# A change to a kernel

A Trainium2 kernel in raw Bass. Each change is traced through the code before it is run; then its result is given, and at the end why.

## The inputs

From the reference program:

~~~python
kernel_name = 'mk_decoder_postln_d1_seqx_r4_18b121'
~~~

The reference program's inputs, by name, type and shape:

~~~text
x: float32 [8, 112, 256]
ctx_1024: float32 [8, 375, 256]
mask_Bx1x1xS2_ff0: float32 [8, 1, 1, 375]
L0_attn_W1: float32 [256, 256]
L0_attn_b1: float32 [256]
L0_attn_W2: float32 [256, 256]
L0_attn_b2: float32 [256]
L0_attn_W3: float32 [256, 256]
L0_attn_b3: float32 [256]
L0_attn_W4: float32 [256, 256]
L0_attn_b4: float32 [256]
L0_xattn_cq_w: float32 [256, 256]
L0_xattn_cq_b: float32 [256]
L0_xattn_ck_w: float32 [256, 256]
L0_xattn_ck_b: float32 [256]
L0_xattn_cv_w: float32 [256, 256]
L0_xattn_cv_b: float32 [256]
L0_xattn_co_w: float32 [256, 256]
L0_xattn_co_b: float32 [256]
L0_xattn_co_g: float32 [256]
L0_xattn_co_be: float32 [256]
L0_xattn_sq_w: float32 [256, 256]
L0_xattn_sq_b: float32 [256]
L0_xattn_sk_w: float32 [256, 256]
L0_xattn_sk_b: float32 [256]
L0_xattn_sv_w: float32 [256, 256]
L0_xattn_sv_b: float32 [256]
L0_xattn_so_w: float32 [256, 256]
L0_xattn_so_b: float32 [256]
L0_xattn_so_g: float32 [256]
L0_xattn_so_be: float32 [256]
L0_xattn_fi_w: float32 [256, 1024]
L0_xattn_fi_b: float32 [1024]
L0_xattn_fo_w: float32 [1024, 256]
L0_xattn_fo_b: float32 [256]
L0_xattn_fo_g: float32 [256]
L0_xattn_fo_be: float32 [256]
L0_ffn_centroids: float32 [8, 256]
L0_ffn_gamma: float32 [8, 256]
L0_ffn_beta: float32 [8, 256]
L0_ffn_W1: float32 [8, 1024, 256]
L0_ffn_b1: float32 [8, 1024]
L0_ffn_W2: float32 [8, 256, 1024]
L0_ffn_b2: float32 [8, 256]
~~~

## The kernel

This version passes the check below. Parts that the changes do not touch are left out, as marked.

~~~python
import numpy as np
import concourse.bass as bass
from concourse import mybir
from contextlib import ExitStack, nullcontext
F32 = mybir.dt.float32
I32 = mybir.dt.int32
U32 = mybir.dt.uint32
ALU = mybir.AluOpType
ACT = mybir.ActivationFunctionType
AX = mybir.AxisListType
B, S, D, KX = 8, 112, 256, 375
H, HD = 16, 16
F, E = 1024, 8
C = D // 128
FC = F // 128
FEED = [((0, 1), 33.08), ((2, 3), 37.09), ((4, 5), 42.73), ((6,), 47.74), ((7,), 51.26)]
FN = max(len(batches) for batches, _ in FEED) * S
KP, KC = 125, 3
HG = 4
NG = H // HG
GROUPS = B * NG
HB = 128 // HD
VW = 3 * D // 2
SUB = 32
SUBS = 128 // SUB
PARTS = (B * S - 128) // SUB
MIXED = PARTS // SUBS
TILES = E + MIXED
MIXED_AT = 7
EXPERT_AT = [t if t < MIXED_AT else t - 1 for t in range(E + 1)]
PW = 3 * D + F
XW = D + 4
ALPHA, TOKEN, MEAN, RSTD = range(D, XW)
NR = 6
RS, RP, RO = 4, 2, 2
EPS = 1e-5
FAR = 4096.0
RT = 4
PIECES = [FC * len(batches) * S // 448 for batches, _ in FEED]
FIRST_PIECE = [sum(PIECES[:q]) for q in range(len(FEED) + 1)]
SELF_AT = 384
COLS = dict(b1=0, b2=2, b3=4, cqb=6, ckb=8, cvb=10, sqb=12, skb=14, svb=16, fib=18, cog=26, cobe=28,
            sog=30, sobe=32, gamma=34, beta=50, moeb1=66, cent=130)
NCOLS = 146
ROWS = ["b4", "cob", "cog", "cobe", "sob", "sog", "sobe", "fob", "fog", "fobe"]
WEIGHTS = ["W1", "W2", "W3", "W4", "cq", "ck", "cv", "co", "sq", "sk", "sv", "so"]
FIRST_START = (-1.72, -1.29, 0.07, 1.77, 8.94, 13.57, 13.99, 19.52)
FIRST = {"aw": -6.4, "aqk": -8.92, "av": -6.28, "as": -8.17, "at": -6.64, "ay": -5.8, "ab": -2.61, "ax": -1.49}
CONTEXT_START = (0.46, 1.73, 7.28, 13.14, 16.14, 19.64, 23.59, 27.64)
CONTEXT = {"ck": (-1.95, -1.57), "cv": (-1.19, 0.57, 1.02)}
LAG = 8
CROSS = {"cq": (-1.05,), "cy": (5.68,), "cb": (6.17,), "cx": (6.89,)}
SCORES = -0.15
HEADS = (-0.11, -0.1, 0.01, 0.14)
CROSS_GROUP = {"ct": (0.78, 1.46, 1.89)}
PAIR = {"cn": 1.85, "sn": 2.57, "pr": 3, "pv": 3.22}
SELF = {"sqk": (-0.5,), "sv": (0.14,), "sy": (6.36,), "sb": (7.3,), "sx": (8.74,)}
SELF_GROUP = {"sm": 0.03, "st": 0.95}
FEED_STAGES = {"f1": -0.72, "f2": 0.64, "zf": 1.68, "zb": 2.85, "zn": 3.69, "zx": 3.42, "sc": 4.73, "rk": 5.96}
PIECE_PACE = (0.13,)
SHIFT = {("zx", 0): 0.03, ("aqk", 0): -0.43, ("aw", 0): -1.13, ("at", 0): 0.09, ("av", 0): 0.46, ("ab", 0): -1.94,
# ... lines 62 to 115 left out
    ("cv", 8): 0.1, ("pv", 15): -0.09, ("zx", 4): -0.23, ("aqk", 6): -1.93, ("sm", 27): 0.39, ("qk", 19): 0.03, ("qk",
    15): -0.03, ("f1", 4): 0.14, ("qk", 39): -0.08, ("ab", 2): 0.37, ("sm", 4): 0.06, ("ay", 3): 0.18, ("cv",
    23): 0.06, ("sm", 10): 0.15, ("ax", 7): 0.02, ("ay", 1): 0.39, ("sm", 14): -0.02, ("cn", 5): 0.68, ("cx",
    4): -0.29, ("cv", 17): -0.48, ("ay", 5): -0.18, ("en", 0): -2.83, ("sm", 7): -0.01, ("ck", 14): -0.14, ("st",
    10): 0.03, ("cn", 8): 0.25, ("pr", 13): -0.15, ("room", 0): -0.35, ("as", 6): 1.45, ("qk", 16): -0.03, ("pv",
    7): 0.04, ("ei", 0): -1.29, ("cx", 2): -0.01, ("qk", 18): 0.02, ("qk", 13): -0.02, ("qk", 26): -0.07, ("rk",
    2): -0.53, ("sv", 0): -0.08, ("as", 3): 0.04, ("ay", 0): -0.02, ("sx", 0): -0.08, ("tot", 0): 0.84, ("pr",
    9): 0.03, ("qk", 8): 0.01, ("cy", 4): -0.04, ("av", 1): -0.02, ("qk", 0): 0.01, ("qk", 23): -0.07, ("sx", 2): 0.28,
    ("qk", 6): 0.02, ("qk", 10): 0.03, ("aqk", 7): -0.23, ("first", 6): 2.72, ("first", 3): 4.89, ("first", 7): -1.57,
    ("first", 5): 0.54, ("first", 1): 2.77, ("qk", 22): 0.03, ("first", 0): -0.5, ("first", 4): 3.69, ("pr", 2): -0.11,
    ("sm", 2): -0.04, ("first", 2): 0.77, ("at", 2): 0.15, ("st", 2): 0.08, ("sm", 15): -0.04}
LATE = 2
WARM = {("sc", 6): 8, ("rk", 6): 6, ("zx", 7): 6, ("ei", 0): 4}
WARM_FIRST = 6
HEAD = {"en": (1.01,), "ei": (-0.03,), "first": (0.66, 0.67, 0.7, 0.73, 0.75, 0.84, 1.06, 2.07), "tot": (0.64,)}
SEND = (41.49, 44.39, 46.98, 50.42, 51.68, 53.69, 57.74, 57.9)
def aqk_of(u):
    return u if u < 2 else u - u % 2
def batches_of_aqk(u):
    return [u] if u < 2 else [u, u + 1]
def steps():
# ... lines 137 to 160 left out
    last = max(at + SHIFT.get((stage, i), 0) for at, stage, i in due if stage == "rk")
# ... lines 162 to 164 left out
    for _, stage, _ in sorted(due, key=lambda d: d[0]):
        count[stage] = count.get(stage, -1) + 1
        order.append((stage, count[stage]))
    order = [step for step in order if step[0] != "aqk" or aqk_of(step[1]) == step[1]]
    order.insert(min(order.index(("rk", B - LATE - 1)) + 1, order.index(("sc", B - LATE))), ("room", 0))
    for early, later in ((("sc", B - LATE - 1), ("room", 0)), (("room", 0), ("sc", B - LATE)), (("en", 0), ("ei", 0)), (("ei", 0), ("first", 0)), (("rk", B - 1), ("tot", 0)),
                         (("f1", FIRST_PIECE[-1] - 1), ("ei", 0)), (("sm", GROUPS - 1), ("ei", 0))):
        assert order.index(early) < order.index(later), (early, later)
    return order
HALVES = C * B + LAG // 2
SETUP = 18
EARLY_PIECES = FIRST_PIECE[next(q for q, (batches, _) in enumerate(FEED) if B - LATE in batches)]
STEPS = steps()
def number(increments):
    count, before = 0, {}
    for stage in STEPS:
        if stage[0] in increments:
            before[stage] = count
            count += increments[stage[0]]
    return before, count
OUT, N_OUT = number(dict(aw=4, aqk=2, av=1, ay=1, ax=1, ck=1, cv=1, cq=1, pv=1, cy=1, cx=1,
                         sqk=2, sv=1, sy=1, sx=1, f2=1, zx=1, sc=1, rk=1, room=1))
PT, _ = number({"as": 1, "at": 1, "ct": 1, "st": 1, "pr": 1, "f1": 1})
COPIED, _ = number({"at": 1, "ct": 1, "st": 1, "pr": 1})
SCORED, _ = number({"qk": 1})
OPENED, N_NORM = number(dict(ay=1, cy=1, sy=1, f2=1, zf=1))
FINISHED, _ = number(dict(ab=1, cb=1, sb=1, zf=1, zb=1))
FINISHES = dict(ay="ab", cy="cb", sy="sb", f2="zf", zf="zb")
PROBS, _ = number({"as": 1, "cm": 1, "sm": HG})
NEGMAX, _ = number({"as": 1, "sm": 1})
RECIPS, _ = number({"cn": 1, "sn": 1})
RESID, _ = number({"as": 1, "ab": 1, "cb": 1, "sb": 1})
HIDDEN, _ = number({"f1": 1})
KEPT, _ = number({"cq": 1})
def decoder_layer(nc, xT, xrow, ctxT, mask, weights, fi, fo, cols, rows, vb, b2rows, expert_rows, moe, x_slots, x_more, out):
    ctx = ExitStack()
    with ctx:
        def sb(name, shape, dt=F32):
            return ctx.enter_context(nc.sbuf_tensor(name, shape, dt))
        def sem(name):
            return ctx.enter_context(nc.semaphore(name))
        MOE_WORDS = E * 2 * C * F
        ARENA = 48834
        arena = sb("arena", [128, ARENA])
        top = [0]
        def take(words):
            top[0] += words
            assert top[0] <= ARENA, top
            return arena[:, top[0] - words:top[0]]
        def ring(words, shape, n=2):
            names, sizes = shape
            return take(n * words).rearrange(f"p (r {' '.join(names)}) -> p r {' '.join(names)}", r=n, **dict(zip(names, sizes)))
# ... lines 217 to 258 left out
        spread = take(len(ROWS) * D).rearrange("p (r d) -> p r d", r=len(ROWS))
        R = {name: spread[0:S, i] for i, name in enumerate(ROWS)}
        row_bias = {"c": v_bias[:, 0], "s": v_bias[:, 1]}
        W = {name: (wA, wC, wS)[i // 4][:, i % 4] for i, name in enumerate(WEIGHTS)}
        moe_w = arena[:, 0:MOE_WORDS].rearrange("p (e w) -> p e w", e=E)
        words = MOE_WORDS // E
        assert first_end >= words and cross_end >= 5 * words and self_end >= MOE_WORDS and E * D <= C * F, (first_end, cross_end, self_end)
        done_T = x3T.rearrange("p c n -> p (c n)")
        xs_early = done_T[:, 0:XW]
        xsn_early = done_T[:, XW:XW + D]
        assert XW + D <= (B - LATE) * S
        def at_late(words, at):
            assert MOE_WORDS + at + words <= ARENA
            return arena[:, MOE_WORDS + at:MOE_WORDS + at + words]
        xsT = at_late(2 * C * 128, 0).rearrange("p (r c s) -> p r c s", r=2, c=C)
        hidT = at_late(2 * F, 512).rearrange("p (r f s) -> p r f s", r=2, f=FC)
        xs = at_late(4 * XW, 2560).rearrange("p (r d) -> p r d", r=4)
        xsn = at_late(2 * D, 3600).rearrange("p (r d) -> p r d", r=2)
        yrow = at_late(2 * D, 4112).rearrange("p (r d) -> p r d", r=2)
        ys = at_late(2 * D, 4624).rearrange("p (r d) -> p r d", r=2)
# ... lines 279 to 286 left out
        xrows = sb("xrows", [128, B, XW])
        x1 = xrows[:, :, 0:D]
        consts = sb("consts", [128, NCOLS])
        ident = sb("ident", [128, 128])
# ... lines 291 to 305 left out
        first = sb("first", [128, B])
# ... lines 307 to 319 left out
        slotf = sb("slotf", [128, B])
# ... lines 321 to 325 left out
        base = sb("base", [128, E])
# ... lines 327 to 333 left out
        tile_token = sb("tile_token", [128, TILES], U32)
        scores = ctx.enter_context(nc.psum_tensor("bank_scores", [128, RS * 512], F32))
        score_bank = [scores[:, b * 512:(b + 1) * 512] for b in range(RS)]
        pt_bank = [ctx.enter_context(nc.psum_tensor(f"bank_pt{i}", [128, 512], F32)) for i in range(RP)]
        out_bank = [ctx.enter_context(nc.psum_tensor(f"bank_out{i}", [128, 512], F32)) for i in range(RO)]
        bank = [*score_bank, *pt_bank, *out_bank]
        total_of = bank[5][:, 384:384 + E]
        def col(name, i=0, p=128):
            return consts[0:p, COLS[name] + i:COLS[name] + i + 1]
        w_first, w_second, w_third, w_cross, w_out, w_self, w_ffn = [sem(n) for n in "w_first w_second w_third w_cross w_out w_self w_ffn".split()]
# ... lines 344 to 346 left out
        setup, setup_dve, pool_setup, biases_added = sem("setup"), sem("setup_dve"), sem("pool_setup"), sem("biases_added")
# ... lines 348 to 353 left out
        (e_chain, p_chain, x5_stats, x5_vareps, x5_rstd, best_ready, best_scaled, exped, alphaed, picked, placed, scattered, totals, more_placed,
         more_scattered, moe_in0, t_normed, t_xT_full, t_xT_ready, t_gained, t_rows_full, t_rows_ready, t_hid_full, t_hid_ready,
         t_y_full, t_based, t_y_added, t_stats, t_rstd, t_y_ready,
         early_in, early_normed, counted) = [sem(n) for n in (
            "e_chain p_chain x5_stats x5_vareps x5_rstd best_ready best_scaled exped alphaed picked placed scattered totals more_placed "
            "more_scattered moe_in0 t_normed t_xT_full t_xT_ready t_gained t_rows_full t_rows_ready t_hid_full t_hid_ready "
            "t_y_full t_based t_y_added t_stats t_rstd t_y_ready "
            "early_in early_normed counted").split()]
        moe_in = [moe_in0] + [sem(f"moe_in{e}") for e in range(1, E)]
        y_sent = (sem("y_sent0"), sem("y_sent1"))
        tile_in = [sem(f"tile_in{i}") for i in range(4)]
# ... lines 365 to 368 left out
        def pt_read(n):
            stage = stage_of_pt[n]
            if stage[0] == "f1":
                return hidden_ready, HIDDEN[stage] + 1
            return (probs_ready, PROBS[stage] + 1) if stage[0] == "as" else (pt_free, COPIED[stage] + 1)
        def scores_read(n, b):
            return [(scores_masked, n * HG + b + 1)] * (n < GROUPS) + [(probs_ready, PROBS["sm", n - LAG] + b + 1) for _ in range(n >= LAG)]
        def pieces(i):
            q = next(q for q in range(len(FEED)) if i < FIRST_PIECE[q + 1])
            batches, per = FEED[q][0], FC // PIECES[q]
            return q, batches, len(batches) * S, range((i - FIRST_PIECE[q]) * per, (i - FIRST_PIECE[q] + 1) * per)
        def all_probs(kind, n):
            return PROBS["cm", n * HG + HG - 1] + 1 if kind == "c" else PROBS["sm", n] + HG
        def halves(i):
            return [(kind, h, at) for kind, h, at in (("c", i, 0), ("s", i - LAG // 2, S)) if 0 <= h < C * B]
        def group(n):
            u, g = divmod(n, NG)
            return u, g, g // 2, g % 2
        def mixed(t):
            return 0 if t == MIXED_AT else t - E if t > E else None
        def tile_rows(t):
            src, n = (x_slots, EXPERT_AT[t]) if mixed(t) is None else (x_more, mixed(t))
            return src[n * 128:(n + 1) * 128, :]
        def parts_used(engine):
            engine.wait_ge(more_placed, 3)
            return engine.value_load(parts_total[0:1, 0:1], min_val=0, max_val=PARTS)
        def when_used(engine, used, t):
            return engine.If(used > SUBS * (t - E)) if t > E else nullcontext()
        @block.sync
        def _(sp):
# ... lines 399 to 435 left out
            for e in range(5, E):
                sp.dma_start(moe_w[:, e], moe[e]).then_inc(moe_in[e], 16)
            sp.wait_ge(scattered, 16 * (B - LATE))
            sp.wait_ge(hidden_ready, EARLY_PIECES)
            sp.dma_start(xs_early, x_slots[0:128, :]).then_inc(early_in, 16)
            sp.wait_ge(out_full, OUT["f2", B - 1] + 1)
            sp.dma_start(b2_sb.rearrange("p e d -> p (e d)"), b2rows.to_broadcast([128, E * D])).then_inc(moe_b2_in, 16)
            sp.wait_ge(out_free, N_OUT)
            sp.wait_ge(scattered, 16 * B)
            used = None
            for t in range(1, TILES):
                if t == MIXED_AT:
                    sp.wait_ge(more_scattered, 16 * B)
                if t == E + 1:
                    used = parts_used(sp)
                with when_used(sp, used, t):
                    if t >= 4:
                        sp.wait_ge(t_stats, t - 3)
                    sp.dma_start(xs[:, t % 4], tile_rows(t)).then_inc(tile_in[t % 4], 16)
            for t in (E - 1, E):
                sp.wait_ge(y_sent[t % 2], 16 * (t // 2 + 1))
        @block.tensor
        def _(pe):
            mm = nc.tensor.matmul
            def out_slot(n):
                if n >= RO:
                    pe.wait_ge(out_free, n - RO + 1)
                return out_bank[n % RO]
            def pt_slot(n):
                if n >= RP:
                    pe.wait_ge(*pt_read(n - RP))
                return pt_bank[n % RP]
            def project_T(slot, w, src):
                dst = out_slot(slot)
                for m in range(C):
                    for k in range(C):
                        last = mm(dst[:, m * S:(m + 1) * S], w[:, k, m * 128:(m + 1) * 128], src[:, k], start=k == 0, stop=k == C - 1)
                last.then_inc(out_full, 1)
            def project_keys(slot, m, src):
                dst = out_slot(slot)
                for k in range(C):
                    last = mm(dst[:, 0:KX], W["ck"][:, k, m * 128:(m + 1) * 128], src[:, k], start=k == 0, stop=k == C - 1)
                last.then_inc(out_full, 1)
            def project_rows(slot, src, w, rows=S):
                dst = out_slot(slot)
                for k in range(C):
                    last = mm(dst[0:rows, 0:D], src[:, k], w[:, k], start=k == 0, stop=k == C - 1)
                last.then_inc(out_full, 1)
            def transposed_rows(slot, src):
                dst = out_slot(slot)
                for m in range(C):
                    last = nc.tensor.transpose(dst[:, m * S:(m + 1) * S], src[:, m * 128:(m + 1) * 128], ident[0:S, 0:S])
                last.then_inc(out_full, 1)
            def first_layer(t, chunks_of=range(FC)):
                w1 = moe_w[:, EXPERT_AT[t], 0:C * F].rearrange("p (c f) -> p c f", c=C)
                for f in chunks_of:
                    for c in range(C):
                        last = mm(bank[2 * (t % 2) + f // 4][:, f % 4 * 128:(f % 4 + 1) * 128],
                                  w1[:, c, f * 128:(f + 1) * 128], xsT[:, t % 2, c], start=c == 0, stop=c == C - 1)
                    if f % 4 == 3:
                        last.then_inc(t_hid_full, 1)
            def second_layer(t):
                w2 = moe_w[:, EXPERT_AT[t], C * F:].rearrange("p (f d) -> p f d", f=FC)
                for f in range(FC):
                    if f % 4 == 0:
                        pe.wait_ge(t_hid_ready, 2 * t + f // 4 + 1)
                    last = mm(bank[6 + t % 2][:, 0:D], hidT[:, t % 2, f], w2[:, f], start=f == 0, stop=f == FC - 1)
                last.then_inc(t_y_full, 1)
            def tile_transposed(j):
                pe.wait_ge(t_normed, j + 1)
                if j >= 2:
                    pe.wait_ge(t_xT_ready, j - 1)
                for c in range(C):
                    last = nc.tensor.transpose(bank[4 + j % 2][:, c * 128:(c + 1) * 128],
                                               xsn[:, j % 2, c * 128:(c + 1) * 128], ident[:, :])
                last.then_inc(t_xT_full, 1)
            pe.wait_ge(setup, 1)
            for n in range(WARM_FIRST):
                mm(bank[0][:, 0:128], ident[:, :], ident[:, :], start=True, stop=True)
            for stage, i in STEPS:
# ... lines 516 to 683 left out
                elif stage == "rk":
                    pe.wait_ge(picked, i + 1)
                    dst = out_slot(slot)
                    if i:
                        mm(dst[0:S, 0:E], ones[0:S, 0:S], chosen[0:S, i - 1], start=True, stop=False)
                    mm(dst[0:S, 0:E], lower[:, :], onehot[0:S, i], start=i == 0, stop=True).then_inc(out_full, 1)
                elif stage == "room":
                    pe.wait_ge(counted, 1)
                    mm(out_slot(slot)[0:1, 0:1], chosen[0:S, B - LATE - 1, 0:1], ones[0:S, 0:1], start=True, stop=True).then_inc(out_full, 1)
                elif stage == "ei":
                    pe.wait_ge(early_normed, 1)
                    pe.wait_ge(probs_ready, PROBS["sm", GROUPS - 1] + HG)
                    for c in range(C):
                        last = nc.tensor.transpose(bank[2 + c][:, 0:128], xsn_early[:, c * 128:(c + 1) * 128], ident[:, :])
                    last.then_inc(t_xT_full, 1)
                elif stage == "tot":
                    pe.wait_ge(hidden_ready, FIRST_PIECE[-1])
                    pe.wait_ge(placed, B)
                    mm(total_of, ones[0:S, :], chosen[0:S, B - 1], start=True, stop=True).then_inc(totals, 1)
                elif stage == "first":
                    if i == 0:
                        pe.wait_ge(moe_in[0], 16)
                        pe.wait_ge(t_xT_ready, 1)
                    first_layer(0, (i,))
                for n in range(WARM.get((stage, i), 0)):
                    if n == 0:
                        pe.wait_ge(probs_ready, PROBS["sm", GROUPS - 1] + HG)
                    mm(bank[0][:, 0:128], ident[:, :], ident[:, :], start=True, stop=True)
            pe.wait_ge(out_free, N_OUT)
            second_layer(0)
            tile_transposed(1)
            used = None
            for t in range(1, TILES):
                m, halves_of = mixed(t), [bank[2 * (t % 2) + half] for half in range(2)]
                if t == 5:
                    used = parts_used(pe)
                def hidden_of_rows(half):
                    pe.wait_ge(t_rows_ready, 2 * m + half + 1)
                    for f in range(4):
                        last = nc.tensor.transpose(halves_of[half][:, f * 128:(f + 1) * 128],
                                                   hid_rows[:, (4 * half + f) * 128:(4 * half + f + 1) * 128], ident[:, :])
                    last.then_inc(t_hid_full, 1)
                with when_used(pe, used, t):
                    if m is None:
                        pe.wait_ge(moe_in[EXPERT_AT[t]], 16)
                    else:
                        for k in range(SUBS):
                            pe.wait_ge(part_in[k], 16 * (m + 1))
                    pe.wait_ge(t_xT_ready, t + 1)
                    if t >= 2:
                        pe.wait_ge(t_hid_ready, 2 * (t - 1))
                    if m is None:
                        first_layer(t)
# ... lines 737 to 766 left out
        def _(dve):
            v = nc.vector
            chain = [0]
            def link(ins):
                chain[0] += 1
                ins.then_inc(dve_chain, 1)
            def linked():
                dve.wait_ge(dve_chain, chain[0])
# ... lines 775 to 783 left out
            def full(n):
                dve.wait_ge(out_full, n + 1)
                return out_bank[n % RO]
            def been_used(stage, i):
                if i >= 0:
                    dve.wait_ge(out_full, OUT[stage, i] + 1)
            def heads_of(dst, src, bias):
                def pairs(rows):
                    return rows.rearrange("p (a h d) -> p a h d", h=2, d=HD)
                return v.tensor_tensor(dst.rearrange("p (a x d) -> p a x d", x=3, d=HD)[:, :, 0::2], pairs(src), pairs(bias), ALU.add)
            def add_bias(dst, src, bias):
                return v.tensor_tensor(dst, src[:, 0:C * S].rearrange("p (c s) -> p c s", c=C),
                                       consts[:, COLS[bias]:COLS[bias] + C].unsqueeze(2).to_broadcast([128, C, S]), ALU.add)
            def open_norm(stage, i):
                k = OPENED[stage, i]
                if k >= NR:
                    was, wi = next(s for s, n in OPENED.items() if n == k - NR)
                    dve.wait_ge(norm_done, FINISHED[FINISHES[was], wi] + 1)
                    if was == "zf":
                        assert STEPS.index(("sc", wi)) < STEPS.index((stage, i))
                        dve.wait_ge(out_full, OUT["zx", wi] + 1)
                    if was in ("cy", "sy"):
                        dve.wait_ge(out_full, OUT[was[0] + "x", wi] + 1)
                        dve.wait_ge(resid_ready, RESID[was[0] + "b", wi] + 1)
                return k
            def take_stats(k):
                v.bn_stats(stats[0:S, k % NR], ybuf[0:S, k % NR]).then_inc(dve_chain, 1)
                chain[0] += 1
                linked()
                v.bn_aggr(meanvar[0:S, k % NR], stats[0:S, k % NR]).then_inc(stats_ready, 1)
            for stage, i in STEPS:
# ... lines 815 to 988 left out
                elif stage == "rk":
# ... lines 990 to 995 left out
                    link(v.scalar_tensor_tensor(slotf[0:S, i:i + 1], rank[0:S, i:i + 1], ebase[0:S, i:i + 1], past[0:S, i:i + 1],
                                                ALU.add, ALU.max))
                    linked()
                    v.tensor_scalar(token_slot[0:S, i:i + 1], slotf[0:S, i:i + 1], spare[0:S, 0, i:i + 1], None, ALU.min).then_inc(placed, 1)
                elif stage == "room":
                    v.tensor_scalar(room[0:1], full(slot)[0:1, 0:1], -1.0, 128.0, ALU.mult, ALU.add).then_inc(out_free, 1)
                    dve.wait_ge(out_free, slot + 1)
                    dve.wait_ge(counted, 1)
                    counts = chosen[0:1, B - LATE - 1, 0:1]
                    link(v.scalar_tensor_tensor(counts, room[0:1], 0.0, counts, ALU.max, ALU.add))
                elif stage == "en":
                    dve.wait_ge(early_in, 16)
                    v.tensor_scalar(xsn_early, xs_early[:, 0:D], xs_early[:, MEAN:MEAN + 1], xs_early[:, RSTD:RSTD + 1],
                                    ALU.subtract, ALU.mult).then_inc(early_normed, 1)
            dve.wait_ge(out_free, N_OUT)
            def place_rest():
                ec = [0]
                def elink(ins):
                    ec[0] += 1
                    ins.then_inc(e_chain, 1)
                    dve.wait_ge(e_chain, ec[0])
                dve.wait_ge(totals, 1)
                v.tensor_tensor(over[:, :, :], total_of.unsqueeze(2).to_broadcast([128, E, PARTS]),
                                thr[:, :].unsqueeze(1).to_broadcast([128, E, PARTS]), ALU.is_gt)\
                    .then_inc(more_placed, 1)
                dve.wait_ge(more_placed, 1)
                elink(v.reduce_sum(nmore[:, :], over[:, :, :], axis=AX.X))
                elink(v.tensor_copy(ends[:, 0:1], nmore[:, 0:1]))
                for e in range(1, E):
                    elink(v.tensor_tensor(ends[:, e:e + 1], ends[:, e - 1:e], nmore[:, e:e + 1], ALU.add))
                elink(v.tensor_tensor(base[:, :], ends[:, :], nmore[:, :], ALU.subtract))
                elink(v.tensor_scalar(base[:, :], base[:, :], float(SUB), -128.0, ALU.mult, ALU.add))
                elink(v.tensor_tensor(rt[0:S], onehot[0:S], base[0:S].unsqueeze(1).to_broadcast([S, B, E]), ALU.mult))
                elink(v.reduce_sum(slotf[0:S], rt[0:S], axis=AX.X))
                elink(v.tensor_tensor(slotf[0:S], slotf[0:S], rank[0:S], ALU.add))
                elink(v.tensor_scalar(past[0:S], rank[0:S], 127.5, FAR, ALU.is_lt, ALU.mult))
                elink(v.tensor_tensor(slotf[0:S], slotf[0:S], past[0:S], ALU.max))
                v.tensor_tensor(token_slot2[0:S], slotf[0:S], spare[0:S, 1], ALU.min).then_inc(more_placed, 1)
            def name_parts():
                ec = [0]
                def elink(ins):
                    ec[0] += 1
                    ins.then_inc(p_chain, 1)
                    dve.wait_ge(p_chain, ec[0])
# ... lines 1040 to 1049 left out
            def normalise_tile(j):
                dve.wait_ge(tile_in[j % 4], 16 * (j // 4 + (j % 4 > 0)))
                x = xs[:, j % 4]
                if j >= 2:
                    dve.wait_ge(t_xT_full, j - 1)
                m = mixed(j)
                if m is None:
                    v.tensor_scalar(xsn[:, j % 2], x[:, 0:D], x[:, MEAN:MEAN + 1], x[:, RSTD:RSTD + 1], ALU.subtract, ALU.mult)\
                        .then_inc(t_normed, 1)
                else:
                    dve.wait_ge(params_in[m % 3], 16 * (m // 3 + 1))
                    v.scalar_tensor_tensor(xsn[:, j % 2], x[:, 0:D], x[:, MEAN:MEAN + 1], params[:, m % 3, 0:D],
                                           ALU.subtract, ALU.mult).then_inc(t_gained, 1)
                    dve.wait_ge(t_gained, m + 1)
                    v.scalar_tensor_tensor(xsn[:, j % 2], xsn[:, j % 2], x[:, RSTD:RSTD + 1], params[:, m % 3, D:2 * D],
                                           ALU.mult, ALU.add).then_inc(t_normed, 1)
                v.tensor_copy(tile_token[:, j:j + 1], x[:, TOKEN:TOKEN + 1])
            def base_tile(j):
                if j <= 1:
                    dve.wait_ge(moe_b2_in, 16)
                dve.wait_ge(t_normed, j + 1)
                m = mixed(j)
                x = xs[:, j % 4] if j else xs_early
                v.scalar_tensor_tensor(x[:, 0:D], b2_sb[:, EXPERT_AT[j]] if m is None else params[:, m % 3, 2 * D:3 * D],
                                       x[:, ALPHA:ALPHA + 1], x[:, 0:D], ALU.mult, ALU.add).then_inc(t_based, 1)
            def gain_tile(j):
                dve.wait_ge(t_xT_full, j + 1)
                if j >= 2:
                    dve.wait_ge(t_hid_full, 2 * (j - 1))
                if mixed(j) is not None:
                    v.tensor_copy(xsT[:, j % 2].rearrange("p c s -> p (c s)"), bank[4 + j % 2][:, 0:D]).then_inc(t_xT_ready, 1)
                    return
                for c in range(C):
                    last = v.tensor_scalar(xsT[:, j % 2, c], bank[4 + j % 2][:, c * 128:(c + 1) * 128], col("gamma", EXPERT_AT[j] * C + c), col("beta", EXPERT_AT[j] * C + c),
                                           ALU.mult, ALU.add)
                last.then_inc(t_xT_ready, 1)
            def rows_tile(j):
                m = mixed(j)
                if m:
                    dve.wait_ge(t_hid_full, 2 * (j if m > 1 else MIXED_AT + 1))
                for half in range(2):
                    dve.wait_ge(t_rows_full, 2 * m + half + 1)
                    at = slice(half * F // 2, (half + 1) * F // 2)
                    v.tensor_tensor(hid_rows[:, at], bank[2 * (j % 2) + half][:, :], params[:, m % 3, 3 * D:][:, at], ALU.add)\
                        .then_inc(t_rows_ready, 1)
            def add_tile(j):
                if j >= 2:
                    dve.wait_ge(t_y_ready, j - 1)
                dve.wait_ge(t_based, j + 1)
                dve.wait_ge(t_y_full, j + 1)
                x = xs[:, j % 4] if j else xs_early
                v.scalar_tensor_tensor(yrow[:, j % 2], bank[6 + j % 2][:, 0:D], x[:, ALPHA:ALPHA + 1], x[:, 0:D], ALU.mult, ALU.add)\
                    .then_inc(t_y_added, 1)
                dve.wait_ge(t_y_added, j + 1)
                link(v.bn_stats(stats[:, j % NR], yrow[:, j % 2]))
                linked()
                v.bn_aggr(meanvar[:, j % NR], stats[:, j % NR]).then_inc(t_stats, 1)
            def finish_tile(j):
                dve.wait_ge(t_rstd, j + 1)
                if j >= 2:
                    dve.wait_ge(y_sent[j % 2], 16 * (j // 2))
                v.tensor_scalar(ys[:, j % 2], yrow[:, j % 2], meanvar[:, j % NR, 0:1], rstd[:, j % NR], ALU.subtract, ALU.mult)\
                    .then_inc(t_y_ready, 1)
            v.tensor_copy(tile_token[:, 0:1], xs_early[:, TOKEN:TOKEN + 1]).then_inc(t_normed, 1)
            place_rest()
            normalise_tile(1)
            base_tile(0)
            used = None
            for t in range(TILES + 1):
                for j, step in ((t, rows_tile), (t + 1, gain_tile), (t + 2, normalise_tile), (t - 1, finish_tile), (t, add_tile), (t + 1, base_tile)):
                    if t == 5 and step == add_tile:
                        used = parts_used(dve)
                    if 0 <= j < TILES and not (step == rows_tile and mixed(j) is None):
                        with when_used(dve, used, j):
                            step(j)
                if t == 0:
                    name_parts()
        @block.scalar
        def _(act):
            a = nc.scalar
            act.wait_ge(w_first, 16)
            act.dma_start(wC[:, 0:3], weights[:, 4:7]).then_inc(w_cross, 16)
            act.dma_start(R["cob"], rows[:, D:2 * D].to_broadcast([S, D])).then_inc(cob_in, 16)
# ... lines 1133 to 1136 left out
            for stage, i in STEPS:
# ... lines 1138 to 1179 left out
                elif stage == "f1":
                    q, batches, n, chunks_of = pieces(i)
                    if i == 0:
                        act.wait_ge(zero_in, 16 * TILES)
                    elif i == FIRST_PIECE[q] and q >= 2:
                        act.wait_ge(out_full, OUT["f2", FEED[q - 2][0][-1]] + 1)
                    act.wait_ge(pt_full, PT[stage, i] + 1)
                    for at, f in enumerate(chunks_of):
                        last = a.activation(hiddenT[:, q % 2, f, 0:n], pt_bank[PT[stage, i] % RP][:, at * n:(at + 1) * n], ACT.Gelu, bias=col("fib", f))
                    last.then_inc(hidden_ready, 1)
                elif stage == "ei":
                    act.wait_ge(t_xT_full, 1)
                    for c in range(C):
                        last = a.activation(xsT[:, 0, c], bank[2 + c][:, 0:128], ACT.Identity, bias=col("beta", c), scale=col("gamma", c))
                    last.then_inc(t_xT_ready, 1)
                elif stage == "al":
                    act.wait_ge(best_scaled, i + 1)
                    a.activation(ex[0:S, i:i + 1], best[0:S, i:i + 1], ACT.Tanh).then_inc(exped, 1)
            used = None
# ... lines 1199 to 1215 left out
        def _(pool):
# ... lines 1217 to 1249 left out
            def inverse_deviation(k, rows, stats_sem, ready_sem, n, eps=0):
                pool.wait_ge(stats_sem, n + 1)
                g.tensor_tensor(vareps[0:rows, k % NR], meanvar[0:rows, k % NR, 1:2], scal[0:rows, eps:eps + 1], ALU.add).then_inc(vareps_ready, 1)
                vareps_count[0] += 1
                pool.wait_ge(vareps_ready, vareps_count[0])
                g.tensor_tensor(rstd[0:rows, k % NR], vareps[0:rows, k % NR], scal[0:rows, 1:2], ALU.pow).then_inc(ready_sem, 1)
            chain = 0
            for stage, i in STEPS:
# ... lines 1258 to 1260 left out
                elif stage in ("cn", "sn"):
                    u, m = divmod(i, C)
                    pool.wait_ge(recips_ready, RECIPS[stage, i] + 1)
                    if i >= 2:
                        pool.wait_ge(pt_full, PT["pr", i - 2 + (LAG // 2 if kind == "s" else 0)] + 1)
                    g.tensor_copy(recips[kind][0:S, i % 2].rearrange("p (j q d) -> p j q d", q=2, d=HD),
                                  sums[kind][0:S, u, m * HB:(m + 1) * HB].rearrange("p (q j) -> p j q", q=2).unsqueeze(3).to_broadcast([S, HG, 2, HD])).then_inc(recips_spread, 1)
                elif stage == "as":
                    if i == 0:
                        pool.wait_ge(out_free, OUT["aw", 0] + C + 1)
                    pool.wait_ge(xrow_first_in if i < 4 else xrow_in, 16)
                    g.tensor_tensor(resid[0:S, i], resid[0:S, i], R["b4"], ALU.add).then_inc(resid_ready, 1)
                elif stage == "ab":
                    if i == 0:
                        pool.wait_ge(cob_in, 16)
                    pool.wait_ge(norm_done, FINISHED[stage, i] + 1)
                    g.tensor_tensor(resid[0:S, i], x1[0:S, i], R["cob"], ALU.add).then_inc(resid_ready, 1)
                elif stage == "cq":
                    if i == 0:
# ... lines 1280 to 1313 left out
            def send(j):
                pool.wait_ge(t_y_ready, j + 1)
                if j >= 2:
                    pool.wait_ge(y_sent[j % 2], 16 * (j // 2))
                g.indirect_dma_start(out=out, out_offset=bass.IndirectOffsetOnAxis(ap=tile_token[:, j:j + 1], axis=0),
                                     in_=ys[:, j % 2], in_offset=None, bounds_check=B * S + 255).then_inc(y_sent[j % 2], 16)
            def gather_params(m):
                if m >= 3:
                    pool.wait_ge(t_y_added, 1 + (MIXED_AT if m == 3 else E + m - 3))
                g.indirect_dma_start(out=params[:, m % 3], out_offset=None, in_=expert_rows,
                                     in_offset=bass.IndirectOffsetOnAxis(ap=slot_expert[:, m:m + 1], axis=0),
                                     bounds_check=E - 1).then_inc(params_in[m % 3], 16)
            def gather_part(m, k):
                pool.wait_ge(t_y_full, k + 1 if m == 0 else 1 + (MIXED_AT if m == 1 else E + m - 1))
                g.indirect_dma_start(out=moe_w[:, k], out_offset=None, in_=moe.rearrange("e p w -> (e p) w"),
                                     in_offset=bass.IndirectOffsetOnAxis(ap=part_row[:, SUBS * m + k:SUBS * m + k + 1], axis=0),
                                     bounds_check=E * 128 - 1).then_inc(part_in[k], 16)
# ... lines 1331 to 1372 left out
def kernel(**inputs):
# ... lines 1374 to 1376 left out
    at, xa, mo = "L0_attn_", "L0_xattn_", "L0_ffn_"
    def chunks(w):
        return w.reshape(-1, 128, w.shape[-1]).transpose(1, 0, 2)
    def columns(v):
        return v.reshape(-1, 128).T
# ... lines 1382 to 1408 left out
    ap = {n: nc.dram_tensor(n, v.shape, mybir.dt.from_np(v.dtype), kind="ExternalInput").ap() for n, v in arrays.items()}
    x_slots = nc.dram_tensor("x_slots", ((E + B) * 128, XW), F32, kind="Internal").ap()
    x_more = nc.dram_tensor("x_more", ((MIXED + B) * 128, XW), F32, kind="Internal").ap()
    out = nc.dram_tensor("out", (B * S + 256, D), F32, kind="ExternalOutput").ap()
# ... lines 1413 to 1416 left out
~~~

## The check

Each version is built for the chip and then run in the instruction-level simulator with its race detector on. The run must end, and the outputs must be finite and agree with the reference within bounds. A version can fail by a data race, a semaphore race, a deadlock, NaN or inf, wrong values, a read of memory that it has not written, or a refusal by the build. The simulator fills memory that was never written with NaN and refuses most reads of bytes that still belong to an earlier tile.

## Change 1, to the kernel above

~~~diff
--- before.py
+++ after.py
@@ -116,18 +116,19 @@
     ("cv", 8): 0.1, ("pv", 15): -0.09, ("zx", 4): -0.23, ("aqk", 6): -1.93, ("sm", 27): 0.39, ("qk", 19): 0.03, ("qk",
     15): -0.03, ("f1", 4): 0.14, ("qk", 39): -0.08, ("ab", 2): 0.37, ("sm", 4): 0.06, ("ay", 3): 0.18, ("cv",
     23): 0.06, ("sm", 10): 0.15, ("ax", 7): 0.02, ("ay", 1): 0.39, ("sm", 14): -0.02, ("cn", 5): 0.68, ("cx",
-    4): -0.29, ("cv", 17): -0.48, ("ay", 5): -0.18, ("en", 0): -2.83, ("sm", 7): -0.01, ("ck", 14): -0.14, ("st",
+    4): -0.29, ("cv", 17): -0.48, ("ay", 5): -0.18, ("en", 0): -5.16, ("sm", 7): -0.01, ("ck", 14): -0.14, ("st",
     10): 0.03, ("cn", 8): 0.25, ("pr", 13): -0.15, ("room", 0): -0.35, ("as", 6): 1.45, ("qk", 16): -0.03, ("pv",
-    7): 0.04, ("ei", 0): -1.29, ("cx", 2): -0.01, ("qk", 18): 0.02, ("qk", 13): -0.02, ("qk", 26): -0.07, ("rk",
-    2): -0.53, ("sv", 0): -0.08, ("as", 3): 0.04, ("ay", 0): -0.02, ("sx", 0): -0.08, ("tot", 0): 0.84, ("pr",
+    7): 0.04, ("ei", 0): -3.07, ("cx", 2): -0.01, ("qk", 18): 0.02, ("qk", 13): -0.02, ("qk", 26): -0.07, ("rk",
+    2): -0.53, ("sv", 0): -0.08, ("as", 3): 0.04, ("ay", 0): -0.02, ("sx", 0): -0.08, ("tot", 0): -0.44, ("pr",
     9): 0.03, ("qk", 8): 0.01, ("cy", 4): -0.04, ("av", 1): -0.02, ("qk", 0): 0.01, ("qk", 23): -0.07, ("sx", 2): 0.28,
-    ("qk", 6): 0.02, ("qk", 10): 0.03, ("aqk", 7): -0.23, ("first", 6): 2.72, ("first", 3): 4.89, ("first", 7): -1.57,
-    ("first", 5): 0.54, ("first", 1): 2.77, ("qk", 22): 0.03, ("first", 0): -0.5, ("first", 4): 3.69, ("pr", 2): -0.11,
-    ("sm", 2): -0.04, ("first", 2): 0.77, ("at", 2): 0.15, ("st", 2): 0.08, ("sm", 15): -0.04}
+    ("qk", 6): 0.02, ("qk", 10): 0.03, ("aqk", 7): -0.23, ("first", 6): -0.92, ("first", 3): -0.43, ("first",
+    7): -3.496, ("first", 5): -2.262, ("first", 1): -0.64, ("qk", 22): 0.03, ("first", 0): -0.31, ("first", 4): -0.5,
+    ("pr", 2): -0.11, ("sm", 2): -0.04, ("first", 2): -0.68, ("at", 2): 0.15, ("st", 2): 0.08, ("sm", 15): -0.04,
+    ("xn", 0): -0.4, ("en", 1): -0.98, ("xn", 1): -0.2, ("ei", 1): -0.07, ("se", 0): 0.07, ("se", 1): -0.36}
 LATE = 2
-WARM = {("sc", 6): 8, ("rk", 6): 6, ("zx", 7): 6, ("ei", 0): 4}
+WARM = {("sc", 6): 8, ("rk", 6): 6, ("zx", 7): 3, ("ei", 0): 3}
 WARM_FIRST = 6
-HEAD = {"en": (1.01,), "ei": (-0.03,), "first": (0.66, 0.67, 0.7, 0.73, 0.75, 0.84, 1.06, 2.07), "tot": (0.64,)}
+HEAD = {"en": (1.01, 1.02), "ei": (-0.03, 0.17), "first": (0.66, 0.67, 0.7, 0.73, 0.75, 0.84, 1.06, 2.07), "tot": (0.64,), "xn": (-1.0, 0.25), "se": (0.05, 0.52)}
 SEND = (41.49, 44.39, 46.98, 50.42, 51.68, 53.69, 57.74, 57.9)
 def aqk_of(u):
     return u if u < 2 else u - u % 2
@@ -168,6 +169,7 @@
     order = [step for step in order if step[0] != "aqk" or aqk_of(step[1]) == step[1]]
     order.insert(min(order.index(("rk", B - LATE - 1)) + 1, order.index(("sc", B - LATE))), ("room", 0))
     for early, later in ((("sc", B - LATE - 1), ("room", 0)), (("room", 0), ("sc", B - LATE)), (("en", 0), ("ei", 0)), (("ei", 0), ("first", 0)), (("rk", B - 1), ("tot", 0)),
+                         (("en", 1), ("ei", 1)), (("ei", 0), ("ei", 1)), (("ei", 1), ("se", 0)), (("rk", B - 1), ("se", 1)), (("zn", B - 1), ("xn", 1)), (("xn", 1), ("se", 1)), (("se", 1), ("tot", 0)),
                          (("f1", FIRST_PIECE[-1] - 1), ("ei", 0)), (("sm", GROUPS - 1), ("ei", 0))):
         assert order.index(early) < order.index(later), (early, later)
     return order
@@ -264,14 +266,17 @@
         words = MOE_WORDS // E
         assert first_end >= words and cross_end >= 5 * words and self_end >= MOE_WORDS and E * D <= C * F, (first_end, cross_end, self_end)
         done_T = x3T.rearrange("p c n -> p (c n)")
-        xs_early = done_T[:, 0:XW]
-        xsn_early = done_T[:, XW:XW + D]
-        assert XW + D <= (B - LATE) * S
+        xs_early = done_T[:, 0:2 * XW].rearrange("p (t w) -> p t w", t=2)
+        xsn_early = done_T[:, B * S:B * S + 2 * D].rearrange("p (t d) -> p t d", t=2)
+        sel = [done_T[0:S, k:k + 128] for k in (2 * XW, B * S + 2 * D)]
+        slots = spread[0:S, 0, 0:128]
+        assert 2 * XW + 128 <= (B - LATE) * S and 2 * D + 128 <= (B - LATE) * S
         def at_late(words, at):
             assert MOE_WORDS + at + words <= ARENA
             return arena[:, MOE_WORDS + at:MOE_WORDS + at + words]
         xsT = at_late(2 * C * 128, 0).rearrange("p (r c s) -> p r c s", r=2, c=C)
         hidT = at_late(2 * F, 512).rearrange("p (r f s) -> p r f s", r=2, f=FC)
+        xsn_late = at_late(LATE * D, 1536)[0:S].rearrange("p (u d) -> p u d", u=LATE)
         xs = at_late(4 * XW, 2560).rearrange("p (r d) -> p r d", r=4)
         xsn = at_late(2 * D, 3600).rearrange("p (r d) -> p r d", r=2)
         yrow = at_late(2 * D, 4112).rearrange("p (r d) -> p r d", r=2)
@@ -354,11 +359,11 @@
         (e_chain, p_chain, x5_stats, x5_vareps, x5_rstd, best_ready, best_scaled, exped, alphaed, picked, placed, scattered, totals, more_placed,
          more_scattered, moe_in0, t_normed, t_xT_full, t_xT_ready, t_gained, t_rows_full, t_rows_ready, t_hid_full, t_hid_ready,
          t_y_full, t_based, t_y_added, t_stats, t_rstd, t_y_ready,
-         early_in, early_normed, counted) = [sem(n) for n in (
+         early_in, early_normed, late_normed, selected, counted) = [sem(n) for n in (
             "e_chain p_chain x5_stats x5_vareps x5_rstd best_ready best_scaled exped alphaed picked placed scattered totals more_placed "
             "more_scattered moe_in0 t_normed t_xT_full t_xT_ready t_gained t_rows_full t_rows_ready t_hid_full t_hid_ready "
             "t_y_full t_based t_y_added t_stats t_rstd t_y_ready "
-            "early_in early_normed counted").split()]
+            "early_in early_normed late_normed selected counted").split()]
         moe_in = [moe_in0] + [sem(f"moe_in{e}") for e in range(1, E)]
         y_sent = (sem("y_sent0"), sem("y_sent1"))
         tile_in = [sem(f"tile_in{i}") for i in range(4)]
@@ -437,13 +442,13 @@
                 sp.dma_start(moe_w[:, e], moe[e]).then_inc(moe_in[e], 16)
             sp.wait_ge(scattered, 16 * (B - LATE))
             sp.wait_ge(hidden_ready, EARLY_PIECES)
-            sp.dma_start(xs_early, x_slots[0:128, :]).then_inc(early_in, 16)
+            sp.dma_start(xs_early, x_slots[0:256, :].rearrange("(t p) w -> p t w", t=2)).then_inc(early_in, 16)
             sp.wait_ge(out_full, OUT["f2", B - 1] + 1)
             sp.dma_start(b2_sb.rearrange("p e d -> p (e d)"), b2rows.to_broadcast([128, E * D])).then_inc(moe_b2_in, 16)
             sp.wait_ge(out_free, N_OUT)
             sp.wait_ge(scattered, 16 * B)
             used = None
-            for t in range(1, TILES):
+            for t in (2, 1, *range(3, TILES)):
                 if t == MIXED_AT:
                     sp.wait_ge(more_scattered, 16 * B)
                 if t == E + 1:
@@ -502,7 +507,7 @@
                     last = mm(bank[6 + t % 2][:, 0:D], hidT[:, t % 2, f], w2[:, f], start=f == 0, stop=f == FC - 1)
                 last.then_inc(t_y_full, 1)
             def tile_transposed(j):
-                pe.wait_ge(t_normed, j + 1)
+                pe.wait_ge(t_normed, j)
                 if j >= 2:
                     pe.wait_ge(t_xT_ready, j - 1)
                 for c in range(C):
@@ -691,11 +696,23 @@
                     pe.wait_ge(counted, 1)
                     mm(out_slot(slot)[0:1, 0:1], chosen[0:S, B - LATE - 1, 0:1], ones[0:S, 0:1], start=True, stop=True).then_inc(out_full, 1)
                 elif stage == "ei":
-                    pe.wait_ge(early_normed, 1)
-                    pe.wait_ge(probs_ready, PROBS["sm", GROUPS - 1] + HG)
+                    pe.wait_ge(early_normed, i + 1)
+                    if i == 0:
+                        pe.wait_ge(probs_ready, PROBS["sm", GROUPS - 1] + HG)
+                        for c in range(C):
+                            last = nc.tensor.transpose(bank[2 + c][:, 0:128], xsn_early[:, 0, c * 128:(c + 1) * 128], ident[:, :])
+                        last.then_inc(t_xT_full, 1)
+                    else:
+                        pe.wait_ge(hidden_ready, FIRST_PIECE[-1])
+                        for c in range(C):
+                            mm(bank[4 + c][:, 0:128], xsn_early[:, 1, c * 128:(c + 1) * 128], ident[:, :], start=True, stop=False)
+                elif stage == "se":
+                    pe.wait_ge(late_normed, i + 1)
+                    pe.wait_ge(selected, i + 1)
                     for c in range(C):
-                        last = nc.tensor.transpose(bank[2 + c][:, 0:128], xsn_early[:, c * 128:(c + 1) * 128], ident[:, :])
-                    last.then_inc(t_xT_full, 1)
+                        last = mm(bank[4 + c][:, 0:128], xsn_late[:, i, c * 128:(c + 1) * 128], sel[i], start=False, stop=i == LATE - 1)
+                    if i == LATE - 1:
+                        last.then_inc(t_xT_full, 1)
                 elif stage == "tot":
                     pe.wait_ge(hidden_ready, FIRST_PIECE[-1])
                     pe.wait_ge(placed, B)
@@ -711,7 +728,6 @@
                     mm(bank[0][:, 0:128], ident[:, :], ident[:, :], start=True, stop=True)
             pe.wait_ge(out_free, N_OUT)
             second_layer(0)
-            tile_transposed(1)
             used = None
             for t in range(1, TILES):
                 m, halves_of = mixed(t), [bank[2 * (t % 2) + half] for half in range(2)]
@@ -996,6 +1012,9 @@
                     link(v.scalar_tensor_tensor(slotf[0:S, i:i + 1], rank[0:S, i:i + 1], ebase[0:S, i:i + 1], past[0:S, i:i + 1],
                                                 ALU.add, ALU.max))
                     linked()
+                    if i >= B - LATE:
+                        dve.wait_ge(hidden_ready, EARLY_PIECES)
+                        v.tensor_scalar(sel[i - B + LATE], slots, slotf[0:S, i:i + 1], None, ALU.is_equal).then_inc(selected, 1)
                     v.tensor_scalar(token_slot[0:S, i:i + 1], slotf[0:S, i:i + 1], spare[0:S, 0, i:i + 1], None, ALU.min).then_inc(placed, 1)
                 elif stage == "room":
                     v.tensor_scalar(room[0:1], full(slot)[0:1, 0:1], -1.0, 128.0, ALU.mult, ALU.add).then_inc(out_free, 1)
@@ -1005,8 +1024,14 @@
                     link(v.scalar_tensor_tensor(counts, room[0:1], 0.0, counts, ALU.max, ALU.add))
                 elif stage == "en":
                     dve.wait_ge(early_in, 16)
-                    v.tensor_scalar(xsn_early, xs_early[:, 0:D], xs_early[:, MEAN:MEAN + 1], xs_early[:, RSTD:RSTD + 1],
+                    v.tensor_scalar(xsn_early[:, i], xs_early[:, i, 0:D], xs_early[:, i, MEAN:MEAN + 1], xs_early[:, i, RSTD:RSTD + 1],
                                     ALU.subtract, ALU.mult).then_inc(early_normed, 1)
+                elif stage == "xn":
+                    u = B - LATE + i
+                    dve.wait_ge(hidden_ready, FIRST_PIECE[-1])
+                    dve.wait_ge(x5_rstd, u + 1)
+                    v.tensor_scalar(xsn_late[:, i], xrows[0:S, u, 0:D], xrows[0:S, u, MEAN:MEAN + 1], xrows[0:S, u, RSTD:RSTD + 1],
+                                    ALU.subtract, ALU.mult).then_inc(late_normed, 1)
             dve.wait_ge(out_free, N_OUT)
             def place_rest():
                 ec = [0]
@@ -1067,9 +1092,14 @@
             def base_tile(j):
                 if j <= 1:
                     dve.wait_ge(moe_b2_in, 16)
-                dve.wait_ge(t_normed, j + 1)
+                    dve.wait_ge(early_normed, 2)
+                if j == 1:
+                    dve.wait_ge(tile_in[1], 16)
+                    v.tensor_copy(tile_token[:, 1:2], xs[:, 1, TOKEN:TOKEN + 1])
+                if j >= 2:
+                    dve.wait_ge(t_normed, j)
                 m = mixed(j)
-                x = xs[:, j % 4] if j else xs_early
+                x = xs[:, j % 4] if j else xs_early[:, 0]
                 v.scalar_tensor_tensor(x[:, 0:D], b2_sb[:, EXPERT_AT[j]] if m is None else params[:, m % 3, 2 * D:3 * D],
                                        x[:, ALPHA:ALPHA + 1], x[:, 0:D], ALU.mult, ALU.add).then_inc(t_based, 1)
             def gain_tile(j):
@@ -1097,7 +1127,7 @@
                     dve.wait_ge(t_y_ready, j - 1)
                 dve.wait_ge(t_based, j + 1)
                 dve.wait_ge(t_y_full, j + 1)
-                x = xs[:, j % 4] if j else xs_early
+                x = xs[:, j % 4] if j else xs_early[:, 0]
                 v.scalar_tensor_tensor(yrow[:, j % 2], bank[6 + j % 2][:, 0:D], x[:, ALPHA:ALPHA + 1], x[:, 0:D], ALU.mult, ALU.add)\
                     .then_inc(t_y_added, 1)
                 dve.wait_ge(t_y_added, j + 1)
@@ -1110,16 +1140,15 @@
                     dve.wait_ge(y_sent[j % 2], 16 * (j // 2))
                 v.tensor_scalar(ys[:, j % 2], yrow[:, j % 2], meanvar[:, j % NR, 0:1], rstd[:, j % NR], ALU.subtract, ALU.mult)\
                     .then_inc(t_y_ready, 1)
-            v.tensor_copy(tile_token[:, 0:1], xs_early[:, TOKEN:TOKEN + 1]).then_inc(t_normed, 1)
+            v.tensor_copy(tile_token[:, 0:1], xs_early[:, 0, TOKEN:TOKEN + 1]).then_inc(t_normed, 1)
             place_rest()
-            normalise_tile(1)
             base_tile(0)
             used = None
             for t in range(TILES + 1):
                 for j, step in ((t, rows_tile), (t + 1, gain_tile), (t + 2, normalise_tile), (t - 1, finish_tile), (t, add_tile), (t + 1, base_tile)):
                     if t == 5 and step == add_tile:
                         used = parts_used(dve)
-                    if 0 <= j < TILES and not (step == rows_tile and mixed(j) is None):
+                    if 0 <= j < TILES and not (step == rows_tile and mixed(j) is None) and not (step == gain_tile and j == 1):
                         with when_used(dve, used, j):
                             step(j)
                 if t == 0:
@@ -1188,9 +1217,17 @@
                         last = a.activation(hiddenT[:, q % 2, f, 0:n], pt_bank[PT[stage, i] % RP][:, at * n:(at + 1) * n], ACT.Gelu, bias=col("fib", f))
                     last.then_inc(hidden_ready, 1)
                 elif stage == "ei":
+                    if i:
+                        continue
                     act.wait_ge(t_xT_full, 1)
                     for c in range(C):
                         last = a.activation(xsT[:, 0, c], bank[2 + c][:, 0:128], ACT.Identity, bias=col("beta", c), scale=col("gamma", c))
+                    last.then_inc(t_xT_ready, 1)
+                elif stage == "se" and i == LATE - 1:
+                    act.wait_ge(t_xT_full, 2)
+                    for c in range(C):
+                        last = a.activation(xsT[:, 1, c], bank[4 + c][:, 0:128], ACT.Identity, bias=col("beta", EXPERT_AT[1] * C + c),
+                                            scale=col("gamma", EXPERT_AT[1] * C + c))
                     last.then_inc(t_xT_ready, 1)
                 elif stage == "al":
                     act.wait_ge(best_scaled, i + 1)
@@ -1270,6 +1307,10 @@
                         pool.wait_ge(out_free, OUT["aw", 0] + C + 1)
                     pool.wait_ge(xrow_first_in if i < 4 else xrow_in, 16)
                     g.tensor_tensor(resid[0:S, i], resid[0:S, i], R["b4"], ALU.add).then_inc(resid_ready, 1)
+                    if i == B - 1:
+                        pool.wait_ge(resid_ready, RESID[stage, i] + 1)
+                        g.iota(slots, pattern=[[1, 128]], base=128, channel_multiplier=0,
+                               allow_small_or_imprecise_dtypes=True).then_inc(setup, 1)
                 elif stage == "ab":
                     if i == 0:
                         pool.wait_ge(cob_in, 16)
~~~

### Trace

1. The hunks, in order.
 - SHIFT, WARM and HEAD retime `en`, `ei`, `first` and `tot`, and add `en` 1, `ei` 1, `xn` 0-1 and `se` 0-1.
 - `steps` gains order asserts.
 - `xs_early` and `xsn_early` grow to two tiles. `sel`, `slots` and `xsn_late` are new views.
 - Semaphores `late_normed` and `selected` are added.
 - The sync queue loads 256 rows early and takes tiles 2, 1, 3 and onward.
 - `tile_transposed` waits one lower, and its call for tile 1 is gone.
 - PE `ei` 1 and `se` accumulate tile 1's transpose in banks 4 and 5.
 - DVE gets `sel`, `en` 0-1, `xn` and a new `base_tile`. It loses `normalise_tile(1)` and `gain_tile(1)`.
 - ACT gains tile 1. Pool adds an iota.

2. Do the new views collide inside `x3T`? Its length is 2*896 = 1792 words. `xs_early` is 0:520, `sel[0]` 520:648, `xsn_early` 896:1408 and `sel[1]` 1408:1536. Batches 0-5 own 0:672 and 896:1568. All four views fit, disjoint. Batch 6 starts at 672 and 1568. `sel` waits `hidden_ready` at EARLY_PIECES, and the early DMA waits for the same count. `EARLY_PIECES` counts every f1 piece before the group holding batch 6, so reads of these columns are over.

3. Who writes `slots`, and when? It is `spread` row 0, which is `R["b4"]`. Pool's `as` reads it for all batches. At `i == B - 1` Pool waits `resid_ready` for that very add, then the iota writes 128..255 on 112 partitions. The later reader is DVE in `rk` 6 and 7. The increment goes to `setup`, which DVE does not wait on again in the printed lines. However, Pool runs the iota before `ab` and the later steps, whose `resid_ready` and rstd results DVE consumes. By the Trainium skill's GPSIMD page each core takes its next instruction only after its share of the last, and a completion needs all eight cores, so a later Pool completion covers the iota.

4. Can the extra `setup` increment satisfy a wait for SETUP = 18 too soon? The setup lines are left out. If Pool issued the 18, the iota comes after them in queue order. The printed wait `setup, 1` sits at PE's start. No fault follows from the printed lines.

5. Is the sum mathematically right? `ei` 1 gives `xsn_early[:,1].T` through `ident` with start=True. `se` adds lhsT [112,128] times `sel` [112,128], giving [128,128]. Column k collects the late token whose `slotf` is 128+k. Expert 1 owns rows 128-255, since `EXPERT_AT[1]` is 1. A rank past the tile is raised by `past` (FAR = 4096) and matches nothing. Empty rows depend on the zero fill, as tile 0's do. The scalar operand `slotf` is read after `linked()`. Flags are start at `ei` 1, False at `se` 0, stop at `se` 1.

6. Can anything clear the accumulate bits in between? The other user of bank 5 is `total_of`, start=True at columns 384:392. The assert puts `se` 1 before `tot`. Warm matmuls use bank 0, and `first` uses banks 0 and 1. The last two f1 pieces (448 words each, PIECES[4] = 2) occupy both pt banks, and `ei` 1 waits for all `hidden_ready`. Bits and occupancy close.

7. Does PE's `tot` meet ACT in bank 5? ACT waits `t_xT_full, 2`, then reads bank 4, then bank 5 columns 0:128. `tot` waits only `hidden_ready` and `placed`, not `t_xT_ready` 2. DVE then reads `total_of` in `place_rest`. The bytes are disjoint (0:128 against 384:392), so no value is damaged by overlap of addresses. The Trainium skill's PSUM page nevertheless calls two engines in one bank and quadrant at the same time a collision, reads included. `tot` is eight columns wide and ACT spends its first activation on bank 4, so the write probably ends first. This remains a possible B.

8. The early load reads rows 128:256 while scatters of batches 6 and 7 may write them. If such a scatter landed first, the row would be counted twice. The Pool scatter lines are left out. The sync queue waits for exactly `16 * (B - LATE)`, and that count identifies batches 0-5 only if scatter 6 is held behind them. Whether it also waits for `early_in` cannot be seen, so this stays open.

9. `xsn_late` lies at late offset 1536:2048, inside `hidT[:,1]` (1536:2560). `hidT[:,1]` is written only after tile 1's first layer, which PE issues after `se`. The earlier owner of those words is in left-out lines. `xn` waits for all gelus and for `x5_rstd` 7 or 8, which covers its `xrows` operands. ACT now writes `xsT[:,1]` before N_OUT; its first tile is already written at that stage, next door.

10. Semaphore counts.
 - `t_normed`: the token copy gives 1, tile 2 gives 2. `tile_transposed(2)` waits 2, a middle tile 5 waits 5, and `base_tile(2)` waits 2.
 - `t_xT_full`: `ei` 0 gives 1, `se` 1 gives 2, tile 2 gives 3.
 - `t_xT_ready`: ACT gives 1 and 2, `gain_tile(2)` gives 3. PE waits for 2 at t=1 ahead of tile 1's first layer.
 - `normalise_tile(4)` waits `t_xT_full` 3, which means tile 2 was transposed out of `xsn[:,0]`. For tile 3 no earlier tile used slot 1.

11. Does tile 1 still have its rows and token? `base_tile(1)` waits `tile_in[1]` at 16 and copies the token. `send(1)` waits `t_y_ready` 2, later on DVE. `xs` slots 2, 1 and 3 have separate semaphores, and the reuse wait `t_stats` from t=4 is unchanged. `base_tile(0)` follows both `en` reads through `early_normed` 2.

12. Deadlock? PE `se` 0 needs `rk` 6 and `xn` 0 on DVE. Nominal times put `xn` 0 at -1.4 and `se` 0 at 0.12 from the last rank. `rk` 7, `zn` 7 and `xn` 1 are asserted ahead of `se` 1. ACT's `continue` skips only `ei` 1. No cycle appears.

13. Weighing: counts, layout and arithmetic agree. The riskiest new access is the early read of rows 128:256, whose ordering line is not printed. Second is bank 5 shared by `tot`, `place_rest` and ACT, with disjoint bytes. For the accumulation itself, `(("se", 1), ("tot", 0))` closes it. A pass is the likelier forecast, with B the likeliest failure.

Verdict before the run: it passes the check (chance of passing: 68 in 100).

### Result

The version failed with a data race.

~~~text
PsumBankConflict: PSUM bank conflict (core 0): Activation READ(bank_pt1) and the earlier PE WRITE(bank_pt1) both use PSUM bank 5, partitions 0-31, and nothing orders them: the earlier instruction is PE instruction #1917 and engine Activation is only synchronized with PE instructions through #1916.
Prior Instruction I-3041 :  PE Matmult wait:S[placed]>=8 out=[dt.float32@bank_pt1_set+384:[[512, 128], [1, 8]]] in=[dt.float32@chosen_set+56:[[64, 112], [1, 8]], dt.float32@ones_set:[[128, 112], [1, 128]]] start_tensor_calc=True stop_tensor_calc=True tile_size=(128, 128) tile_position=(0, 0)  update:S[totals]++1
Current Instruction I-6982 : ACT Activation out=[dt.float32@arena_set+33152:[[48834, 128], [1, 128]]] in=[dt.float32@bank_pt1_set:[[512, 128], [1, 128]], dt.float32@consts_set+53:[[146, 128], [1, 1]], dt.float32@consts_set+37:[[146, 128], [1, 1]], 0] func=ActivationFunctionType.Identity  update:S[t_xT_ready]++1
~~~

## Trying a fix

Step 7 found this fault: I-3041, PE #1917, is `tot` writing `bank_pt1` columns 384:392; I-6982 is ACT's second tile-1 activation, reading columns 0:128 of bank 5. `tot` must wait for `t_xT_ready` 2; through `totals`, that also orders DVE's `place_rest` read after ACT.

~~~diff
--- before.py
+++ after.py
@@ -717,4 +717,5 @@
                     pe.wait_ge(hidden_ready, FIRST_PIECE[-1])
                     pe.wait_ge(placed, B)
+                    pe.wait_ge(t_xT_ready, 2)
                     mm(total_of, ones[0:S, :], chosen[0:S, B - 1], start=True, stop=True).then_inc(totals, 1)
                 elif stage == "first":
~~~

Only the last activation of `se` 1 raises `t_xT_ready` to 2, since `gain_tile(2)` comes later, so the bank 5 read ends before `tot` writes. `(("se", 1), ("tot", 0))` keeps the wait from depending on a later PE step. `tile_transposed(2)` likely already follows the t=1 wait for 2. The remaining risk is a fault hidden after this point, in the reordered tile loads or the unprinted scatter ordering. Chance of passing: 85 in 100.

The patched version passed the check.

The run confirms that with `tot` waiting for `t_xT_ready` 2 the whole check passes, though the patched version was not run on a chip. The wait cures the fault: `totals` carries the same order to DVE's read. It gives up any overlap of `tot`, and of the PE work queued behind it, with ACT's tile 1 activations.

## Why change 1 failed

The rule that decides the case is in the message and on the Trainium skill's PSUM page: two engines with no order between them may not share a bank and quadrant, even in disjoint columns.

Before the change, bank 5 was protected by queue order and `t_normed`: `normalise_tile(1)` followed `place_rest()`, and `gain_tile(1)` read later on DVE.

A chip is exposed too: the PSUM page measures such overlaps as `PSUM_COLLISION` with wrong data. Whether these two short accesses overlap in time was not run.

The trace in hindsight. Step 7 found the exact pair, then discounted it: "`tot` is eight columns wide and ACT spends its first activation on bank 4, so the write probably ends first". That sets estimated timing where an ordering wait is required.

Step 13 repeated the error by ranking disjoint bytes as a mitigation and putting the early row read first.

`place_rest` waits for `totals`, which in the patched version orders DVE's read of `total_of` after ACT's bank 5 read. The early read of rows 128:256 in step 8 remains in the patched version, which the check accepted. Its order against the scatters is not shown by the printed lines.

To carry over. When a PSUM evacuation moves to another engine, list every other access to that bank in the same 32-partition quadrants, disjoint columns included, and demand a semaphore wait, direct or through a chain of waits, for each cross-engine pair. An estimate of which access ends first closes nothing.
